# A change to a kernel

A Trainium2 kernel in raw Bass. Each change is traced through the code before it is run; then its result is given, and at the end why.

## The inputs

From the reference program:

~~~python
kernel_name = 'mk_xattn_ffn_d1_seqx_r4_3b887f'
~~~

The reference program's inputs, by name, type and shape:

~~~text
x: float32 [8, 512, 256]
ctx_1024: float32 [8, 1024, 256]
mask_BxS2_bf1: bool [8, 1024]
L0_xattn_Wq: float32 [1024, 256]
L0_xattn_Wkv: float32 [2048, 256]
L0_xattn_Wout: float32 [256, 1024]
L0_xattn_b_out: float32 [256]
L0_ffn_ln1_g: float32 [256]
L0_ffn_ln1_b: float32 [256]
L0_ffn_w1: float32 [1024, 256]
L0_ffn_b1: float32 [1024]
L0_ffn_ln2_g: float32 [1024]
L0_ffn_ln2_b: float32 [1024]
L0_ffn_w2: float32 [256, 1024]
L0_ffn_b2: float32 [256]
~~~

## The kernel

This version passes the check below. Parts that the changes do not touch are left out, as marked.

~~~python
from contextlib import ExitStack
import concourse.bass as bass
from concourse import mybir
ALU = mybir.AluOpType
ACT = mybir.ActivationFunctionType
F32 = mybir.dt.float32
F32R = mybir.dt.float32r
BF16 = mybir.dt.bfloat16
U8 = mybir.dt.uint8
P = 128
B, NQ, NKV, D = 8, 512, 1024, 256
HEADS, DH = 16, 64
QT = NQ // P
DC = D // P
QUAD = 4
PAIR = QUAD // 2
QUADS = HEADS // QUAD
STEPS = B * QUADS
SLOTS = QUAD * QT
KC = NKV // P
NH = NKV // 512
HID = 1024
HC = HID // P
EPS = 1e-5
# ... lines 25 to 42 left out
TILES_IN = [("xn", 0), ("xn", 1), ("ctx", 0), ("ctx", 1), ("ctx", 2), ("ctx", 3)]
RAW = 2
HALVES = 2
CHUNKS = D // DH
KEYS = 256
# ... lines 48 to 60 stand in the diff
    return not isinstance(at[0], int) or 0 <= step(at) + dn < STEPS
def wait(eng, sem, i, per, off):
    if isinstance(i, int) and per * i + off <= 0:
        return
    assert isinstance(i, int) or per + off > 0
# ... lines 66 to 79 left out
    eng.sem_inc(passed, 1)
def wait_for(eng, sem, count):
    if count > 0:
        eng.wait_ge(sem, count)
# ... lines 84 to 90 stand in the diff
    x = (s - lag) % SLOTS
    return (s - lag) // SLOTS, x // QT, x % QT
def run_loop(eng, body):
    for n in range(-1, STEPS + 2):
        body((n // QUADS, n % QUADS))
class Weights:
# ... lines 97 to 102 stand in the diff
    with ExitStack() as ctx:
        sb = lambda name, shape, dt=F32: ctx.enter_context(nc.sbuf_tensor(name, shape, dt))
        sem = lambda name: ctx.enter_context(nc.semaphore(name))
        rows, xn, yrow = sb("n_rows", [P, QT, D]), sb("n_xn", [P, QT, D]), sb("n_y", [P, QT, D])
        xnt = sb("n_xnt", [P, DC, NQ])
        bout, b2_row = sb("n_bout", [P, D]), sb("b2_row", [P, D])
        ident, ones, half = sb("n_ident", [P, P]), sb("n_ones", [P, P]), sb("n_half", [P, QT])
        stats, mv = sb("n_stats", [P, QT, 6]), sb("n_mv", [P, QT, 2])
        var, rstd = sb("n_var", [P, QT]), sb("n_rstd", [P, QT])
        w1_raw, w2_raw = sb("w1_raw", [P, DC * HID]), sb("w2_raw", [P, HC * D])
        above, below = sb("above", [P, HC * D]), sb("below", [P, HC * D])
        abs_part, w_scale, w_mean = sb("abs_part", [P, 2]), sb("w_scale", [P, 2]), weights.scale
        n2_sb, n2_cols = sb("n2_sb", [P, HC]), sb("n2_cols", [P, HC, P])
        b1_raw, b1_scaled, b1_hi = sb("b1_raw", [2, HID]), sb("b1_scaled", [2, HID]), sb("b1_hi", [2, HID], F32R)
        b1_parts, b1_made = sb("b1_parts", [2, HID], F32R), sem("b1_made")
        ps = ctx.enter_context(nc.psum_tensor("n_ps", [P, DC, NQ], F32))
# ... lines 119 to 121 left out
        stat, aggr, vared, rstded = sem("n_stat"), sem("n_aggr"), sem("n_vared"), sem("n_rstd_s")
# ... lines 123 to 126 left out
        with nc.Block() as block:
            @block.sync
            def _(sp):
                sp.dma_start(rows[:], x[0].rearrange("(t p) d -> p t d", p=P)).then_inc(loaded, 16)
# ... lines 131 to 133 left out
                for dst, src in ((b1_raw, b1), (b2_row, b2)):
                    sp.dma_start(dst[:], src.unsqueeze(0).partition_broadcast(dst.shape[0])).then_inc(vec_in, 16)
# ... lines 136 to 138 left out
                for t in range(HALVES):
                    for h in range(HALVES):
                        first = 0 if h == t else DC
                        sp.dma_start(xnT[0, t, :, first:first + DC],
                                     xnt[h * DH:(h + 1) * DH, :, t * TOKENS:(t + 1) * TOKENS]).then_inc(stored, 16)
                sp.wait_ge(b1_made, 1)
                sp.dma_start(b1_kept, b1_parts[:].bitcast(F32)).then_inc(stored, 16)
                sp.wait_ge(stored, 96)
            @block.gpsimd
            def _(pool):
                pool.dma_start(bout[:], b_out.unsqueeze(0).partition_broadcast(P)).then_inc(bias_in, 16)
                pool.memset(half[:], -0.5).then_inc(const, 1)
                pool.memset(ones[:], 1.0).then_inc(const, 1)
                pool.memset(ident[:], 0.0).then_inc(ident0, 1)
# ... lines 153 to 156 left out
                pool.wait_ge(vared, 1)
                pool.tensor_tensor(rstd[:], var[:], half[:], ALU.pow).then_inc(rstded, 1)
# ... lines 159 to 181 left out
            def _(act):
                for w, src, dst in ((1, w2_raw, below), (0, w1_raw, above)):
                    act.wait_ge(w_in[w], 16)
                    act.activation(dst[:], src[:], ACT.Abs, accum_out=abs_part[:, w:w + 1]).then_inc(absed, 1)
# ... lines 186 to 191 left out
                act.activation(xnt[:], ps[:], ACT.Copy).then_inc(copied, 1)
            @block.vector
            def _(dve):
# ... lines 195 to 203 left out
                dve.tensor_scalar(var[:], mv[:, :, 1], EPS, None, ALU.add).then_inc(vared, 1)
                dve.wait_ge(rstded, 1)
# ... lines 206 to 215 left out
                then(dve.tensor_scalar(w_mean[:], sum_ps[:, 0:2], 1.0 / (HID * D), 1e-5, ALU.mult, ALU.max))
                then(dve.reciprocal(w_scale[:], w_mean[:]))
                then(dve.reciprocal(w_mean[:], w_scale[:]))
                for w, src, t in ((1, w2_raw, weights.t2), (0, w1_raw, weights.t1)):
                    scale = w_scale[:, w:w + 1]
                    then(dve.tensor_scalar(above[:], src[:], scale, 0.5, ALU.mult, ALU.is_gt))
                    then(dve.tensor_scalar(below[:], src[:], scale, -0.5, ALU.mult, ALU.is_lt))
                    dve.tensor_tensor(t[:].rearrange("p c n -> p (c n)"), above[:], below[:], ALU.subtract)\
                        .then_inc(ternary, 1)
                    dve.wait_ge(ternary, 2 - w)
                dve.wait_ge(vec_in, 48)
                then(dve.tensor_scalar(b1_scaled[:], b1_raw[:], w_scale[0:2, 0:1], None, ALU.mult))
                then(dve.tensor_copy(b1_hi[:], b1_scaled[:]))
# ... lines 229 to 235 stand in the diff
def main_stage(nc, x, b_out, ctxT, mask, wq, wk, wv, wo, xnT, y, g1, n1, g2, weights, b1_kept, out):
    with ExitStack() as ctx:
        sb = lambda name, shape, dt=F32: ctx.enter_context(nc.sbuf_tensor(name, shape, dt))
        sem = lambda name: ctx.enter_context(nc.semaphore(name))
        raw_w = sb("raw_w", [P, 2, 512])
        wo_hi, wo_lo = (sb(f"wo_{x}", [P, PAIR, D], F32R) for x in ("hi", "lo"))
        v_sb = sb("v_sb", [P, 2, QUAD, KC, DH])
        probs = sb("probs", [P, 2 * QT, NKV])
        pt = sb("pt", [P, QT, 2, NQ])
        unit_raw = sb("unit_raw", [P, 2, 512])
        u_half, u_raw = sb("u_half", [P, NQ]), sb("u_raw", [P, PAIR, NQ])
        u_hi, u_lo = (sb(f"u_{x}", [P, PAIR, NQ], F32R) for x in ("hi", "lo"))
        y_sb = sb("y_sb", [P, QT, D])
        mask_raw = sb("mask_raw", [P, NKV], U8)
        mask_bias = sb("mask_bias", [P, 2, NKV], BF16)
        low = sb("low", [P, SLOTS])
        x_row, x_n, y_row, x_t = (sb(f"x_{n}", [P, D]) for n in ("row", "n", "y", "t"))
# ... lines 253 to 261 stand in the diff
        t_ps = ctx.enter_context(nc.psum_tensor("t_ps", [P, 2, NQ], F32))
        m_ps = ctx.enter_context(nc.psum_tensor("m_ps", [P, HALVES, 512], F32))
        early, late = ExitStack(), ctx.enter_context(ExitStack())
        sbe = lambda name, shape, dt=F32: early.enter_context(nc.sbuf_tensor(name, shape, dt))
        wq_both = sbe("wq_both", [P, HALVES, 2, DC, QUAD * DH], F32R)
        wq_hi, wq_lo = wq_both[:, :, 0], wq_both[:, :, 1]
        xn_hi, xn_lo = (sbe(f"xn_{x}", [P, CHUNKS, TOKENS], F32R) for x in ("hi", "lo"))
        wk_both = sbe("wk_both", [P, HALVES, 2, DC, QUAD * DH], F32R)
        wk_hi, wk_lo = wk_both[:, :, 0], wk_both[:, :, 1]
        raw_in = sbe("raw_in", [P, RAW, 512])
        ctx_hi, ctx_lo = (sbe(f"ctx_{x}", [P, KC // HALVES, CHUNKS, P], F32R) for x in ("hi", "lo"))
        wv_both = sbe("wv_both", [P, HALVES, 2, DC, QUAD * DH], F32R)
        wv_hi, wv_lo = wv_both[:, :, 0], wv_both[:, :, 1]
        q_both = sbe("q_both", [P, 2, PAIR, 2, NQ], F32R)
        q_hi, q_lo = q_both[:, 0], q_both[:, 1]
        k_hi, k_lo = (sbe(f"k_{x}", [P, QUAD, 512], F32R) for x in ("hi", "lo"))
# ... lines 278 to 284 stand in the diff
        out_sb = sbf("out_sb", [P, 2, QT, D])
        gn, gm = sbf("gn", [P, 2, HID]), sbf("gm", [P, 2, HID])
# ... lines 287 to 293 stand in the diff
        x_normed, y_added = sem("x_normed"), sem("y_added")
        tile_stored = sem("tile_stored")
        loaded = {w: sem(f"loaded_{w}") for w in WEIGHTS}
        piece_in = {(kind, m): sem(f"in_{kind}{m}") for kind, m in TILES_IN}
        split = {k: sem(f"split_{k}") for k in PIECES}
        tile_hi = {k: sem(f"tile_hi_{k}") for k in TILES_OF}
        tile_split = {(k, m): sem(f"tile_split_{k}{m}") for k, m in TILES_IN}
# ... lines 301 to 307 left out
        scored, masked, exped = sem("scored"), sem("masked"), sem("exped")
        inverted, normed = sem("inverted"), sem("normed")
        turned, taken = sem("turned"), [sem("taken_act"), sem("taken_dve")]
        pv = sem("pv")
        q_copied = [sem(f"q_copied{m}") for m in range(PAIR)]
        u_half_ready, u_ready = sem("u_half_ready"), sem("u_ready")
        mask_loaded, bias_ready = sem("mask_loaded"), sem("bias_ready")
# ... lines 315 to 325 stand in the diff
            for kind in kinds:
                eng.wait_ge(unit[kind], PER_QUAD[kind] * STEPS)
        def unit_to_evacuate(s):
            if (s - 1) % SLOTS not in UNITS:
# ... lines 330 to 332 left out
        def part(kind, m, k, q):
            if kind == "q":
                return q[:, m, 0].rearrange("p (t n) -> p t n", t=HALVES)
            return k[:, m // 2 * 2:m // 2 * 2 + 2, m % 2 * KEYS:(m % 2 + 1) * KEYS]
        def halves(tile):
            return tile if len(tile.shape) == 3 else tile.rearrange("p (t n) -> p t n", t=HALVES)
        block = ctx.enter_context(nc.Block())
        @block.sync
        def _(sp):
# ... lines 342 to 374 left out
            def load_tile_in(at, kind, m):
# ... lines 376 to 380 left out
                wait_batch(sp, tile_split[before, m0], at, 1, 2 if p >= RAW else 1)
                dst = raw_in[:, p % RAW]
                if kind == "xn" and m == 0:
                    wait_step(sp, tile_stored, at, 16 * 3, 16 * 3)
                if kind == "ctx":
                    sp.dma_start(dst, ctxT[of_batch(b), :, m].rearrange("o p n -> p (o n)")).then_inc(piece_in[kind, m], 16)
# ... lines 387 to 390 left out
            def load_tile(at):
                if valid(at, 1):
# ... lines 393 to 395 left out
                    rows = x.rearrange("b (t p) d -> (b t) p d", p=P)
# ... lines 397 to 403 left out
            def store_tile_of_xn(at):
                if valid(at, 1):
                    b, tile = at[0] + (at[1] + X_AHEAD) // QT, (at[1] + X_AHEAD) % QT
                    t, cols = tile // HALVES, slice(tile % HALVES * P, (tile % HALVES + 1) * P)
                    wait_step(sp, done["x"], at, 1, 2)
                    for h in range(HALVES):
                        first = 0 if h == t else DC
                        sp.dma_start(xnT[of_batch(b), t, :, first:first + DC, cols].rearrange("o p c q -> p (o c) q"),
                                     x_t[h * DH:(h + 1) * DH].rearrange("p (c q) -> p c q", c=DC)).then_inc(tile_stored, 16)
            def double_queries(at, dn, m):
                if not valid(at, dn):
                    return
                wait_step(sp, done["q"], at, PAIR, PAIR * dn + m + 1)
                for t in range(HALVES):
                    own, other = slice(t * DH, (t + 1) * DH), slice((1 - t) * DH, (2 - t) * DH)
                    sp.dma_start(q_both[own, :, m, 1].bitcast(F32), q_both[other, :, m, 0].bitcast(F32))\
# ... lines 420 to 426 stand in the diff
                sp.wait_ge(out_ready, QT * (b + 1))
                sp.dma_start(out[b].rearrange("(t p) d -> p t d", p=P), out_sb[:, b % 2]).then_inc(out_stored[b % 2], 16)
            def start_feed():
                units_are_over(sp, "q")
                for b in range(2):
                    load_y(b)
                units_are_over(sp, "k")
# ... lines 434 to 440 stand in the diff
                    start_feed()
                if step(at) > STEPS:
                    return
                for kind, m in TILES_IN[:RAW]:
# ... lines 445 to 474 left out
            sp.wait_ge(done["o"], 2 * STEPS)
            sp.dma_start(y[B - 1], y_sb[:]).then_inc(y_stored, 16)
            sp.wait_ge(y_stored, 16 * B)
            sp.wait_ge(tile_stored, 16 * 3 * STEPS)
# ... lines 479 to 482 left out
            for v in range(2):
                sp.wait_ge(out_stored[v], 16 * PAIRS)
        def operands(job):
# ... lines 486 to 490 left out
            return raw_w[:, WEIGHTS.index(kind) % 2].rearrange("p (c n) -> p c n", c=DC), hi[:], lo[:]
        def tile_operands(kind, m):
            src = raw_in[:, TILES_IN.index((kind, m)) % RAW]
            if kind == "ctx":
                return src.rearrange("p (c n) -> p c n", c=CHUNKS), ctx_hi[:, m], ctx_lo[:, m]
            return src.rearrange("p (c n) -> p c n", c=DC), xn_hi[:, DC * m:DC * (m + 1)], xn_lo[:, DC * m:DC * (m + 1)]
        def wait_split(eng, at, kind, dn, count):
            wait_step(eng, split[kind], at, 2 * PIECES[kind], count + 2 * PIECES[kind] * dn)
        def wait_tiles(eng, at, kind, dn, count):
            for m in range(count):
                wait_batch(eng, tile_split[kind, m], at, 1, 1 + (at[1] + dn) // QUADS)
        @block.gpsimd
        def _(pool):
            pool.memset(ident[:], 0.0).then_inc(ident0, 1)
            pool.wait_ge(ident0, 1)
# ... lines 506 to 534 stand in the diff
                    if x == 0:
                        units_are_over(pool, "kv")
                    pool.wait_ge(y_in_s[v], 16 * (x // TILES + 1))
                    wait_for(pool, out_ready, x - TILES + 1)
                    pool.tensor_tensor(yb[:, v, t], y_in[:, v, t], shift_row[:], ALU.add).then_inc(yb_ready, 1)
            def round_and_rest(at, kind, dn, m):
# ... lines 541 to 543 left out
                pool.tensor_scalar(hi, src, 1.0, 1.0, ALU.mult, ALU.mult).then_inc(split[kind], 1)
                if not is_first(at):
                    wait_split(pool, at, kind, dn, 2 * m + 1)
                    pool.tensor_tensor(lo, src, hi.bitcast(F32), ALU.subtract).then_inc(split[kind], 1)
# ... lines 548 to 552 left out
            def split_values(at, kind, dn, m):
                wait_step(pool, u_ready, at, QUAD, QUAD * dn + 2 * (m + 1))
                wait_step(pool, u_half_ready, at, QUAD, QUAD * dn + 2 * (m + 1))
                pool.tensor_tensor(u_raw[:, m], u_raw[:, m], u_half[:], ALU.add).then_inc(u_summed, 1)
# ... lines 557 to 560 left out
            def body(at):
                b, q = at
                for s in range(SLOTS):
                    if s in WEIGHT_SPLITS and has_job(at, *WEIGHT_SPLITS[s][:2]):
                        split_weights(at, *WEIGHT_SPLITS[s])
                    if s == 13 and q == QUADS - 1 and valid(at, 1):
                        wait_batch(pool, mask_loaded, at, 16, 32)
                        wait_step(pool, masked, at, SLOTS, 0)
                        pool.tensor_scalar(mask_bias[:, 0], mask_raw[:], -MASKED, MASKED, ALU.mult,
                                           ALU.add).then_inc(bias_ready, 1)
                    if s == 11 and q == 0 and valid(at, 0):
                        wait_step(pool, masked, at, SLOTS, 0)
                        pool.tensor_scalar(mask_bias[:, 1], mask_raw[:], -MASKED, MASKED, ALU.mult,
                                           ALU.add).then_inc(bias_ready, 1)
                    dn, g, j = at_lag(s, 1)
                    if valid(at, dn):
# ... lines 577 to 579 left out
                        pool.tensor_scalar(tile, tile, rinv[:, t:t + 1], 1.0, ALU.mult, ALU.mult).then_inc(normed, 1)
                    todo = unit_to_evacuate(s)
                    if todo and todo[0] in "kq" and valid(at, todo[1]):
                        kind, dn, m = todo
                        wait_step(pool, unit_hi[kind], at, PER_QUAD[kind], PER_QUAD[kind] * dn + m + 1)
                        pool.tensor_tensor(halves(part(kind, m, k_lo, q_lo)), halves(unit_raw[:, RING.index(UNITS[(s - 1) % SLOTS]) % 2]),
                                           halves(part(kind, m, k_hi, q_hi)).bitcast(F32), ALU.subtract)\
                            .then_inc(done[kind], 1)
                    if s in RESTS_BY_GPSIMD and takes_tiles(at) and not is_first(at):
# ... lines 589 to 591 left out
                        pool.tensor_tensor(lo, src, hi.bitcast(F32), ALU.subtract).then_inc(tile_split[kind, m], 1)
                    if s in VALUE_SPLITS and has_job(at, *VALUE_SPLITS[s][:2]):
                        split_values(at, *VALUE_SPLITS[s])
                    if s == X_VAR and valid(at, 1):
                        wait_step(pool, x_vared, at, 1, 2)
                        pool.tensor_tensor(x_rstd[:], x_var[:], half[:], ALU.pow).then_inc(x_rstded, 1)
                    if s == X_ADD and valid(at, 1):
                        if is_first(at):
# ... lines 600 to 607 stand in the diff
        @block.tensor
        def _(pe):
            def in_halves(hi, lo, at_hi, at_lo, out, rows_in, rows_with, start, stop):
                for w, v in ((hi, at_hi), (hi, at_lo), (lo, at_hi)):
                    first, final = start and w is hi and v is at_hi, stop and w is lo
                    for t in range(HALVES):
                        rows = slice(t * DH, (t + 1) * DH)
                        last = pe.matmul(out(t), rows_in(w[rows]), rows_with(v[rows]), start=first, stop=final)
                return last
            def project(kind, m):
                if kind == "k":
                    pair, sub = m // 2, m % 2
                    for c in range(CHUNKS):
                        last = in_halves(wk_hi, wk_lo, ctx_hi, ctx_lo,
                                         lambda t: m_ps[:, t, 0:KEYS].rearrange("p (a k) -> p a k", a=2),
# ... lines 623 to 640 left out
            def transpose_slot(at, dn, g, j):
# ... lines 642 to 645 left out
                for r in range(2):
                    for t in range(QT):
                        for h in range(2):
                            rows = slice(h * DH, (h + 1) * DH)
# ... lines 650 to 654 left out
            def score(at, s):
                g, j = s // QT, s % QT
                wait_step(pe, exped, at, SLOTS, s - 1)
# ... lines 658 to 668 left out
                last.then_inc(scored, 1)
# ... lines 670 to 715 left out
            def body(at):
                for s in range(SLOTS):
# ... lines 718 to 731 left out
                    if s == X_UNIT and valid(at, 1):
                        wait_step(pe, x_normed, at, 1, 2)
                        for c in range(DC):
                            last = pe.transpose(m_ps[:, 1, c * P:(c + 1) * P], x_n[:, c * P:(c + 1) * P], ident[:])
                        last.then_inc(unit["x"], 1)
                    if jv == QT - 1 and valid(at, dv):
                        values(at, dv, gv, turns)
# ... lines 739 to 744 stand in the diff
                        pe.wait_ge(o_copied, PER_QUAD["o"] * STEPS)
                        pe.wait_ge(o_half, PER_QUAD["o"] * STEPS)
# ... lines 747 to 753 stand in the diff
                    if x == 0:
                        pe.wait_ge(taken[0], STEPS * SLOTS)
# ... lines 756 to 778 stand in the diff
                        pe.wait_ge(taken[1], STEPS * SLOTS)
                    pe.wait_ge(g_lo, x + 1)
                    wait_for(pe, out_ready, x)
                    for c in range(HC):
                        pe.matmul(o_ps[:, 0:D], gt_hi[:, x % 2, c], t2[:, c], start=c == 0, stop=False)
                        last = pe.matmul(o_ps[:, 0:D], gt_lo[:, x % 2, c], t2[:, c], start=False, stop=c == HC - 1)
                    last.then_inc(down, 1)
            pe.wait_ge(ident_ready, 1)
            run_loop(pe, body)
            for f in FEED_LATER:
                feed(f)
        @block.scalar
        def _(act):
            def evacuate(at, s, kind, dn, m):
# ... lines 793 to 808 left out
                if kind == "o":
                    act.activation(unit_raw[:, place % 2], m_ps[:, 1], ACT.Copy).then_inc(o_copied, 1)
                else:
                    act.activation(halves(unit_raw[:, place % 2]), m_ps[:, :, 0:KEYS], ACT.Copy,
                                   scale=1.0 if kind == "k" else -DH ** -0.5).then_inc(freed[kind], 1)
            def round_unit(at, s, kind, dn, m):
                wait_step(act, freed[kind], at, PER_QUAD[kind], PER_QUAD[kind] * dn + m + 1)
                act.activation(part(kind, m, k_hi, q_hi), halves(unit_raw[:, RING.index(UNITS[(s - 1) % SLOTS]) % 2]),
                               ACT.Copy).then_inc(unit_hi[kind], 1)
            def round_tile(at, kind, m):
# ... lines 819 to 821 left out
                else:
                    wait_step(act, unit["k"], at, 4, 4 if m >= DC else 3)
                    wait_step(act, unit["v"], at, 4, m + 1)
                src, hi, lo = tile_operands(kind, m)
                act.activation(hi, src, ACT.Copy).then_inc(tile_hi[kind], 1)
            def take_chunk(at, dn, g, j):
                wait_step(act, turned, at, SLOTS, SLOTS * dn + QT * g + j + 1)
                wait_step(act, pv, at, SLOTS, SLOTS * dn + QT * g + j - 3)
                act.activation(pt[:, j, 0], t_ps[:, 0], ACT.Copy).then_inc(taken[0], 1)
            def body(at):
                for s in range(SLOTS):
                    du, gu, ju = at_lag(s, U_LAG)
                    if s == X_UNIT + 1 and valid(at, 1):
                        wait_step(act, unit["x"], at, 1, 2)
                        wait_step(act, tile_stored, at, 16 * 3, 16 * 3)
                        act.activation(x_t[:], m_ps[:, 1, 0:D], ACT.Copy).then_inc(done["x"], 1)
                    if ju == QT - 1 and valid(at, du):
# ... lines 839 to 841 left out
                        act.activation(u_half[own], m_ps[other, 0], ACT.Copy).then_inc(u_half_ready, 1)
# ... lines 843 to 850 left out
                    if valid(at, de):
# ... lines 852 to 855 left out
                        act.activation(probs[:, t % (2 * QT)], s_ps[:, t % 2], ACT.Exp, bias=low[:, t:t + 1],
                                       scale=-1.0, accum_out=rowsum[:, t:t + 1]).then_inc(exped, 1)
                    if todo and todo[0] in "kq" and valid(at, todo[1]):
                        round_unit(at, s, *todo)
                    for kind, m in TILE_SPLITS.get(s, []) if takes_tiles(at) else ():
# ... lines 861 to 882 stand in the diff
                        act.wait_ge(vec_in, 48)
                        units_are_over(act, "k")
                    act.wait_ge(h_turned, x + 1)
                    wait_for(act, h_lo, x - 1)
                    for c in range(DC):
# ... lines 888 to 900 stand in the diff
        @block.vector
        def _(dve):
            def add_output(at, s, dn, m, half):
                n = PER_QUAD["o"] * dn + m
                dst = y_sb[:, 2 * m:2 * m + 2].rearrange("p t d -> p (t d)")
                if half == 0:
# ... lines 907 to 909 left out
                    dve.tensor_tensor(dst, m_ps[:, 0], dst, ALU.add).then_inc(o_half, 1)
                else:
                    wait_step(dve, o_half, at, 2, n + 1)
                    wait_step(dve, o_copied, at, 2, n + 1)
                    dve.tensor_tensor(dst, unit_raw[:, RING.index(UNITS[(s - 1) % SLOTS]) % 2], dst, ALU.add)\
# ... lines 915 to 919 left out
            def body(at):
                for s in range(SLOTS):
                    if is_first(at) and s in WEIGHT_SPLITS and has_job(at, *WEIGHT_SPLITS[s][:2]):
# ... lines 923 to 925 left out
                        dve.tensor_tensor(lo, src, hi.bitcast(F32), ALU.subtract).then_inc(split[kind], 1)
                    du, gu, ju = at_lag(s, U_LAG)
                    if ju == QT - 1 and valid(at, du):
# ... lines 929 to 931 left out
                        dve.tensor_copy(u_raw[own, gu // 2], m_ps[own, 0]).then_inc(u_ready, 1)
# ... lines 933 to 939 left out
                    if valid(at, 0):
                        wait_step(dve, scored, at, SLOTS, s + 1)
# ... lines 942 to 944 left out
                        bias = mask_bias[:, at[1] // 2].rearrange("p (h k) -> p h k", h=NH)
# ... lines 946 to 949 left out
                    if valid(at, de):
                        t = QT * ge + je
                        wait_step(dve, exped, at, SLOTS, SLOTS * de + t + 1)
                        dve.reciprocal(rinv[:, t:t + 1], rowsum[:, t:t + 1]).then_inc(inverted, 1)
                    for rests in (RESTS_BY_VECTOR, RESTS_BY_GPSIMD) if is_first(at) else (RESTS_BY_VECTOR,):
                        if s in rests and takes_tiles(at):
# ... lines 956 to 958 left out
                            dve.tensor_tensor(lo, src, hi.bitcast(F32), ALU.subtract).then_inc(tile_split[kind, m], 1)
# ... lines 960 to 963 left out
                    if s == X_STATS and valid(at, 1):
                        wait_step(dve, x_in, at, 16, 32)
                        dve.bn_stats(x_stats[:], x_row[:]).then_inc(x_stat, 1)
                    if s == X_MEAN and valid(at, 1):
                        wait_step(dve, x_stat, at, 1, 2)
                        dve.bn_aggr(x_mv[:], x_stats[:]).then_inc(x_aggr, 1)
                    if s == X_VAR and valid(at, 1):
                        wait_step(dve, x_aggr, at, 1, 2)
                        dve.tensor_scalar(x_var[:], x_mv[:, 1:2], EPS, None, ALU.add).then_inc(x_vared, 1)
                    if s == X_NORM and valid(at, 1):
                        wait_step(dve, unit["x"], at, 1, 1)
# ... lines 975 to 1053 stand in the diff
def build(nc, x, ctxT, mask, wq, wk, wv, wo, b_out, g1, n1, w1T, b1, g2, n2, w2T, b2, out):
    xnT = nc.dram_tensor("xn_scratch", (B + 1, HALVES, DH, CHUNKS, TOKENS), F32, kind="Internal").ap()
    b1_kept = nc.dram_tensor("b1_scratch", (2, HID), F32, kind="Internal").ap()
    y = nc.dram_tensor("y_scratch", (B + 1, P, QT, D), F32, kind="Internal").ap()
    with ExitStack() as ctx:
        weights = Weights(lambda name, shape, dt=F32: ctx.enter_context(nc.sbuf_tensor(name, shape, dt)))
        first_stage(nc, x, b_out, w1T, w2T, b1, n2, b2, weights, xnT, y, b1_kept)
        main_stage(nc, x, b_out, ctxT, mask, wq, wk, wv, wo, xnT, y, g1, n1, g2, weights, b1_kept, out)
def lay_out(inputs):
    import numpy as np
    get = {k: np.asarray(v) for k, v in inputs.items()}
    inner = HEADS * DH
    cols = QUAD * DH
    def quads(w):
        return np.ascontiguousarray(w.reshape(QUADS, cols, DC, P).transpose(0, 3, 2, 1)).reshape(QUADS, P, DC * cols)
# ... lines 1069 to 1110 left out
~~~

## The check

Each version is built for the chip and then run in the instruction-level simulator with its race detector on. The run must end, and the outputs must be finite and agree with the reference within bounds. A version can fail by a data race, a semaphore race, a deadlock, NaN or inf, wrong values, a read of memory that it has not written, or a refusal by the build. The simulator fills memory that was never written with NaN and refuses most reads of bytes that still belong to an earlier tile. The race detector takes semaphore waits and drains, with what follows from them, as order. Queue order serves between TensorE's matmuls and transposes, except in the row-tile case below; on another engine it does not order a compute instruction's write after an earlier compute instruction's read, whatever the distance. It also counts as data races, when nothing orders them, two engines on one PSUM bank and 32-partition quadrant, reads included; two matmuls from different row tiles of one tiling mode into one bank and quadrant; and two Pool instructions in which different Q7 cores both read or both write the same 16 partitions, the cores being counted from each operand's start partition. A wait on an engine's compute instruction covers its earlier compute instructions. Most reads of SBUF or PSUM bytes last written under another tensor's name are refused, padding included.

## Change 1, to the kernel above

~~~diff
--- before.py
+++ after.py
@@ -48,13 +48,14 @@
 TOKENS = NQ // HALVES
 TILES = 2 * QT
 TILES_ALL = B * QT
-Y_LEAD, Z_LEAD, HN_LEAD, H_LEAD, PARTS_LEAD, YB_LEAD = 5, 4, 3, 2, 1, 3
-STATS_LAG, NORM_LAG, TURN_LAG, DOWN_LAG, OUT_LAG = 1, 2, 3, 4, 5
+Y_LEAD, HN_LEAD, YB_LEAD, H_LEAD = 4, 3, 3, 2
+TURN_LAG, DOWN_LAG, OUT_LAG = 2, 3, 3
 STORE_LAG = 3
 PAIRS = B // 2
-FEED_AT = {(STEPS - 1, 11): -5, (STEPS - 1, 13): -4, (STEPS, 1): -3, (STEPS, 5): -2, (STEPS, 6): -1, (STEPS, 7): 0,
-           (STEPS, 8): 1, (STEPS, 12): 2, (STEPS + 1, 0): 3}
-FEED_LATER = range(4, TILES_ALL + OUT_LAG)
+FEED_AT = {(STEPS - 1, 8): -4, (STEPS - 1, 12): -3, (STEPS, 5): -2, (STEPS, 6): -1, (STEPS, 9): 0,
+           (STEPS, 10): 1, (STEPS + 1, 0): 2}
+FEED_BESIDE_AT = {**{at: f for at, f in FEED_AT.items() if f != 1}, (STEPS, 13): 1}
+FEED_LATER = range(3, TILES_ALL + OUT_LAG)
 def step(at):
     return QUADS * at[0] + at[1]
 def valid(at, dn):
@@ -84,7 +85,7 @@
 def tile_ok(f, lag):
     return 0 <= f - lag < TILES_ALL
 def stats_ok(f):
-    return -Y_LEAD <= f < TILES_ALL + STATS_LAG
+    return -Y_LEAD <= f < TILES_ALL
 def stats_done(f):
     return f + Y_LEAD + 1
 def at_lag(s, lag):
@@ -97,6 +98,7 @@
     def __init__(self, sb):
         self.t1, self.t2 = sb("t1", [P, DC, HID], F32R), sb("t2", [P, HC, D], F32R)
         self.scale = sb("w_mean", [P, 2])
+        self.inv_sq = sb("w2_inv_sq", [P, 1])
         self.two_ones = sb("two_ones", [P, P], F32R)
         self.shift_row = sb("shift_row", [P, D])
 def first_stage(nc, x, b_out, w1T, w2T, b1, n2, b2, weights, xnT, y, b1_kept):
@@ -229,7 +231,9 @@
                 then(dve.tensor_tensor(b1_parts[:], b1_scaled[:], b1_hi[:].bitcast(F32), ALU.subtract))
                 dve.tensor_copy(b1_parts[0:1], b1_hi[0:1].bitcast(F32)).then_inc(b1_made, 1)
                 then(dve.tensor_scalar(weights.two_ones[:], ones[:], 0.0, None, ALU.mult))
-                dve.tensor_copy(weights.two_ones[0:2], ones[0:2])
+                for h in range(HALVES):
+                    dve.tensor_copy(weights.two_ones[h * DH:h * DH + 2], ones[h * DH:h * DH + 2])
+                dve.tensor_tensor(weights.inv_sq[:], w_scale[:, 1:2], w_scale[:, 1:2], ALU.mult)
                 dve.wait_ge(shifted, 1)
                 dve.scalar_tensor_tensor(weights.shift_row[:], n2_ps[:, 0:D], w_mean[:, 1:2], b2_row[:],
                                          ALU.mult, ALU.add)
@@ -253,9 +257,9 @@
         bout, half = sb("bout", [P, D]), sb("half", [P, 1])
         x_stats, x_mv, x_var, x_rstd = sb("x_stats", [P, 6]), sb("x_mv", [P, 2]), sb("x_var", [P, 1]), sb("x_rstd", [P, 1])
         t1, t2, shift_row = weights.t1, weights.t2, weights.shift_row
-        half4, g1_sb, n1_sb = sb("half4", [P, QT]), sb("g1_sb", [P, DC]), sb("n1_sb", [P, DC])
-        g_stats, y_stats, z_stats = sb("g_stats", [P, 2, 2, 6]), sb("y_stats", [P, 2, 6]), sb("z_stats", [P, 2, 6])
-        mv, var, rstd, gbias = sb("f_mv", [P, 2, 3, 2]), sb("f_var", [P, 2, 3]), sb("f_rstd", [P, 2, 3]), sb("gbias", [P, 2])
+        half2, g1_sb, n1_sb = sb("half2", [P, 2]), sb("g1_sb", [P, DC]), sb("n1_sb", [P, DC])
+        g_stats, y_stats = sb("g_stats", [P, 2, 2, 6]), sb("y_stats", [P, 2, 6])
+        mv, var, rstd, neg_mean = sb("f_mv", [P, 2, 2, 2]), sb("f_var", [P, 2, 2]), sb("f_rstd", [P, 4, 2]), sb("neg_mean", [P, 2])
         rowsum, rinv = sb("rowsum", [P, SLOTS]), sb("rinv", [P, SLOTS])
         ident = sb("ident", [P, P])
         s_ps = ctx.enter_context(nc.psum_tensor("s_ps", [P, 2, NH, 512], F32))
@@ -278,7 +282,7 @@
         early.close()
         sbf = lambda name, shape, dt=F32: late.enter_context(nc.sbuf_tensor(name, shape, dt))
         y_in = sbf("y_in", [P, 2, QT, D])
-        z, hn, ht_hi, ht_lo = sbf("z", [P, 2, D]), sbf("hn", [P, 2, D]), sbf("ht_hi", [P, 2, DC, P], F32R), sbf("ht_lo", [P, 2, DC, P], F32R)
+        hn, ht_hi, ht_lo = sbf("hn", [P, 4, D]), sbf("ht_hi", [P, 2, DC, P], F32R), sbf("ht_lo", [P, 2, DC, P], F32R)
         g2_row, ht = sbf("g2_row", [P, HID]), sbf("ht", [P, 4, DC, P])
         b1_parts = sbf("b1_parts_f", [P, HID], F32R)
         act_out, yb = sbf("act_out", [P, 2, HID]), sbf("yb", [P, 2, QT, D])
@@ -287,7 +291,9 @@
         gt_hi, gt_lo = sbf("gt_hi", [P, 2, HC, P], F32R), sbf("gt_lo", [P, 2, HC, P], F32R)
         f_ps = s_ps[:].rearrange("p r h n -> p r (h n)")
         h_ps, o_ps = t_ps[:, 0], t_ps[:, 1]
-        g_ps = m_ps[:].rearrange("p t (c q) -> p (t c) q", q=P)
+        g_ps = m_ps[:].rearrange("p h (c q) -> p h c q", q=DH)
+        def by_token_half(tile):
+            return tile.rearrange("p c (h q) -> p h c q", h=HALVES)
         ident0, ident_ready = sem("ident0"), sem("ident_ready")
         bout_in, half_set, x_in = sem("bout_in"), sem("half_set"), sem("x_in")
         x_stat, x_aggr, x_vared, x_rstded = sem("x_stat"), sem("x_aggr"), sem("x_vared"), sem("x_rstded")
@@ -315,11 +321,11 @@
         y_loaded, y_stored = sem("y_loaded"), sem("y_stored")
         vec_in, y_in_s, b1_in = sem("f_vec_in"), [sem("y_in_s0"), sem("y_in_s1")], sem("b1_in")
         b1_zeroed = sem("b1_zeroed")
-        half4_set, mv_set = sem("half4_set"), sem("mv_set")
-        z_ready, hn_ready, yb_ready = sem("z_ready"), sem("hn_ready"), sem("yb_ready")
+        half2_set, mv_set = sem("half2_set"), sem("mv_set")
+        hn_ready, yb_ready = sem("hn_ready"), sem("yb_ready")
         stat, aggr, vared, rstded = sem("f_stat"), sem("f_aggr"), sem("f_vared"), sem("f_rstded")
         h_turned, h_taken, h_hi, h_lo = sem("h_turned"), sem("h_taken"), sem("h_hi"), sem("h_lo")
-        up, gelued, gbiased = sem("up"), sem("gelued"), sem("gbiased")
+        up, gelued, negated = sem("up"), sem("gelued"), sem("negated")
         gn_ready, gm_ready, g_turned, g_hi, g_lo = (sem(n) for n in ("gn_ready", "gm_ready", "g_turned", "g_hi", "g_lo"))
         down, out_ready, out_stored = sem("down"), sem("out_ready"), [sem("out_stored0"), sem("out_stored1")]
         def units_are_over(eng, kinds):
@@ -420,7 +426,7 @@
                         .then_inc(q_copied[m], 16)
             def load_y(b):
                 if b >= 2:
-                    sp.wait_ge(z_ready, QT * (b - 1))
+                    sp.wait_ge(hn_ready, QT * (b - 1))
                     sp.wait_ge(yb_ready, QT * (b - 1))
                 sp.dma_start(y_in[:, b % 2], y[b]).then_inc(y_in_s[b % 2], 16)
             def store_out(b):
@@ -434,7 +440,8 @@
                 for dst, src in ((g1_sb[:], g1), (n1_sb[:], n1), (g2_row[:], g2.unsqueeze(0).partition_broadcast(P))):
                     sp.dma_start(dst, src).then_inc(vec_in, 16)
                 sp.wait_ge(b1_zeroed, 1)
-                sp.dma_start(b1_parts[0:2].bitcast(F32), b1_kept).then_inc(b1_in, 16)
+                for h in range(HALVES):
+                    sp.dma_start(b1_parts[h * DH:h * DH + 2].bitcast(F32), b1_kept).then_inc(b1_in, 16)
             def body(at):
                 b, q = at
                 if step(at) == STEPS:
@@ -506,29 +513,28 @@
             pool.affine_select(out=ident[:], in_=ident[:], compare_op=ALU.not_equal, fill=1.0, base=0,
                                pattern=[[-1, P]], channel_multiplier=1).then_inc(ident_ready, 1)
             pool.memset(half[:], -0.5).then_inc(half_set, 1)
-            pool.memset(half4[:], -0.5).then_inc(half4_set, 1)
+            pool.memset(half2[:], -0.5).then_inc(half2_set, 1)
             pool.wait_ge(half_set, 1)
             def feed(f):
-                if tile_ok(f, NORM_LAG):
-                    k = f - NORM_LAG + 1
-                    if k == 1:
+                if f == -Y_LEAD:
+                    pool.wait_ge(half2_set, 1)
+                    for kind, m in TILES_IN:
+                        pool.wait_ge(tile_split[kind, m], B)
+                    pool.tensor_scalar(b1_parts[:], mask_raw[:], 0.0, 0.0, ALU.mult, ALU.mult).then_inc(b1_zeroed, 1)
+                if tile_ok(f, 0):
+                    if f == 0:
                         pool.wait_ge(vec_in, 48)
-                    pool.wait_ge(gn_ready, k)
-                    wait_for(pool, g_turned, k - 2)
-                    pool.tensor_tensor(gm[:, (k - 1) % 2], gn[:, (k - 1) % 2], g2_row[:], ALU.mult).then_inc(gm_ready, 1)
-                if stats_ok(f):
-                    if f == -Y_LEAD:
-                        pool.wait_ge(half4_set, 1)
-                        for kind, m in TILES_IN:
-                            pool.wait_ge(tile_split[kind, m], B)
-                        pool.tensor_scalar(b1_parts[:], mask_raw[:], 0.0, 0.0, ALU.mult, ALU.mult).then_inc(b1_zeroed, 1)
-                    pool.wait_ge(vared, stats_done(f))
-                    pool.tensor_tensor(rstd[:, f % 2], var[:, f % 2], half4[:, 0:3], ALU.pow).then_inc(rstded, 1)
-                if tile_ok(f, -PARTS_LEAD):
-                    x = f + PARTS_LEAD
+                    pool.wait_ge(gn_ready, f + 1)
+                    wait_for(pool, g_turned, f - 1)
+                    pool.tensor_tensor(gm[:, f % 2], gn[:, f % 2], g2_row[:], ALU.mult).then_inc(gm_ready, 1)
+                if tile_ok(f, -H_LEAD):
+                    x = f + H_LEAD
                     pool.wait_ge(h_hi, x + 1)
                     pool.tensor_tensor(ht_lo[:, x % 2], ht[:, x % 2], ht_hi[:, x % 2].bitcast(F32),
                                        ALU.subtract).then_inc(h_lo, 1)
+                if stats_ok(f):
+                    pool.wait_ge(vared, stats_done(f))
+                    pool.tensor_tensor(rstd[:, f % 4], var[:, f % 2], half2[:], ALU.pow).then_inc(rstded, 1)
                 if tile_ok(f, -YB_LEAD):
                     x = f + YB_LEAD
                     v, t = x // QT % 2, x % QT
@@ -600,8 +606,8 @@
                             pool.wait_ge(bout_in, 16)
                         wait_step(pool, tile_stored, at, 16 * 3, 16 * 3)
                         pool.tensor_tensor(y_row[:], x_row[:], bout[:], ALU.add).then_inc(y_added, 1)
-                    if (step(at), s) in FEED_AT:
-                        feed(FEED_AT[step(at), s])
+                    if (step(at), s) in FEED_BESIDE_AT:
+                        feed(FEED_BESIDE_AT[step(at), s])
             run_loop(pool, body)
             for f in FEED_LATER:
                 feed(f)
@@ -739,6 +745,23 @@
                     if (step(at), s) in FEED_AT:
                         feed(FEED_AT[step(at), s])
             def feed(f):
+                if tile_ok(f, 0):
+                    if f == 0:
+                        pe.wait_ge(exped, STEPS * SLOTS)
+                        pe.wait_ge(b1_in, 32)
+                    wait_for(pe, gelued, f - 1)
+                    for h in range(HALVES):
+                        rows = slice(h * DH, (h + 1) * DH)
+                        pe.matmul(f_ps[:, f % 2, h * 512:(h + 1) * 512], weights.two_ones[rows],
+                                  b1_parts[rows, h * 512:(h + 1) * 512], start=True, stop=False)
+                    pe.wait_ge(h_lo, f + 1)
+                    for c in range(DC):
+                        for part_of_h in (ht_hi, ht_lo):
+                            for h in range(HALVES):
+                                last = pe.matmul(f_ps[:, f % 2, h * 512:(h + 1) * 512], part_of_h[:, f % 2, c],
+                                                 t1[:, c, h * 512:(h + 1) * 512], start=False,
+                                                 stop=c == DC - 1 and part_of_h is ht_lo)
+                    last.then_inc(up, 1)
                 if tile_ok(f, TURN_LAG):
                     x = f - TURN_LAG
                     if x == 0:
@@ -747,7 +770,9 @@
                     pe.wait_ge(gm_ready, x + 1)
                     wait_for(pe, g_lo, x)
                     for c in range(HC):
-                        last = pe.transpose(g_ps[:, c], gm[:, x % 2, c * P:(c + 1) * P], ident[:])
+                        for h in range(HALVES):
+                            rows = slice(h * DH, (h + 1) * DH)
+                            last = pe.transpose(g_ps[:, h, c], gm[rows, x % 2, c * P:(c + 1) * P], ident[rows, rows])
                     last.then_inc(g_turned, 1)
                 if tile_ok(f, -H_LEAD):
                     x = f + H_LEAD
@@ -756,23 +781,8 @@
                     pe.wait_ge(hn_ready, x + 1)
                     wait_for(pe, h_taken, x)
                     for c in range(DC):
-                        last = pe.transpose(h_ps[:, c * P:(c + 1) * P], hn[:, x % 2, c * P:(c + 1) * P], ident[:])
+                        last = pe.transpose(h_ps[:, c * P:(c + 1) * P], hn[:, x % 4, c * P:(c + 1) * P], ident[:])
                     last.then_inc(h_turned, 1)
-                if tile_ok(f, 0):
-                    if f == 0:
-                        pe.wait_ge(exped, STEPS * SLOTS)
-                        pe.wait_ge(b1_in, 16)
-                    pe.wait_ge(h_lo, f + 1)
-                    wait_for(pe, gelued, f - 1)
-                    for c in range(DC):
-                        for part_of_h in (ht_hi, ht_lo):
-                            for h in range(2):
-                                pe.matmul(f_ps[:, f % 2, h * 512:(h + 1) * 512], part_of_h[:, f % 2, c],
-                                          t1[:, c, h * 512:(h + 1) * 512], start=c == 0 and part_of_h is ht_hi, stop=False)
-                    for h in range(2):
-                        last = pe.matmul(f_ps[:, f % 2, h * 512:(h + 1) * 512], weights.two_ones[:],
-                                         b1_parts[:, h * 512:(h + 1) * 512], start=False, stop=True)
-                    last.then_inc(up, 1)
                 if tile_ok(f, DOWN_LAG):
                     x = f - DOWN_LAG
                     if x == 0:
@@ -861,22 +871,16 @@
                         round_tile(at, kind, m)
                     if burst and valid(at, dt):
                         take_chunk(at, dt, gt, jt)
-                    if (step(at), s) in FEED_AT:
-                        feed(FEED_AT[step(at), s])
+                    if (step(at), s) in FEED_BESIDE_AT:
+                        feed(FEED_BESIDE_AT[step(at), s])
             def feed(f):
-                if tile_ok(f, NORM_LAG):
-                    x = f - NORM_LAG
-                    if x == 0:
-                        act.wait_ge(scored, STEPS * SLOTS)
-                    act.wait_ge(gbiased, x + 1)
-                    wait_for(act, gm_ready, x - 1)
-                    act.activation(gn[:, x % 2], act_out[:, x % 2], ACT.Identity, bias=gbias[:, x % 2:x % 2 + 1],
-                                   scale=rstd[:, (f - 1) % 2, 0:1]).then_inc(gn_ready, 1)
-                if tile_ok(f, TURN_LAG):
-                    x = f - TURN_LAG
-                    act.wait_ge(g_turned, x + 1)
-                    wait_for(act, down, x - 1)
-                    act.activation(gt_hi[:, x % 2], g_ps, ACT.Copy).then_inc(g_hi, 1)
+                if tile_ok(f, 0):
+                    if f == 0:
+                        units_are_over(act, "kv")
+                    wait_for(act, gn_ready, f - 1)
+                    act.wait_ge(up, f + 1)
+                    act.activation(act_out[:, f % 2], f_ps[:, f % 2], ACT.Gelu,
+                                   scale=weights.scale[:, 0:1]).then_inc(gelued, 1)
                 if tile_ok(f, -H_LEAD):
                     x = f + H_LEAD
                     if x == 0:
@@ -888,13 +892,16 @@
                         last = act.activation(ht[:, x % 2, c], h_ps[:, c * P:(c + 1) * P], ACT.Identity,
                                               bias=n1_sb[:, c:c + 1], scale=g1_sb[:, c:c + 1])
                     last.then_inc(h_taken, 1)
+                if tile_ok(f, TURN_LAG):
+                    x = f - TURN_LAG
+                    act.wait_ge(g_turned, x + 1)
+                    wait_for(act, down, x - 1)
+                    act.activation(by_token_half(gt_hi[:, x % 2]), g_ps, ACT.Copy).then_inc(g_hi, 1)
                 if tile_ok(f, 0):
-                    if f == 0:
-                        units_are_over(act, "kv")
-                    wait_for(act, gn_ready, f - 1)
-                    act.wait_ge(up, f + 1)
-                    act.activation(act_out[:, f % 2], f_ps[:, f % 2], ACT.Gelu,
-                                   scale=weights.scale[:, 0:1]).then_inc(gelued, 1)
+                    act.wait_ge(negated, f + 1)
+                    wait_for(act, gm_ready, f - 1)
+                    act.activation(gn[:, f % 2], act_out[:, f % 2], ACT.Identity, bias=neg_mean[:, f % 2:f % 2 + 1],
+                                   scale=1.0).then_inc(gn_ready, 1)
             run_loop(act, body)
             for f in FEED_LATER:
                 feed(f)
@@ -975,79 +982,67 @@
                         wait_step(dve, x_rstded, at, 1, 2)
                         dve.tensor_scalar(x_n[:], x_row[:], x_mv[:, 0:1], x_rstd[:, 0:1],
                                           ALU.subtract, ALU.mult).then_inc(x_normed, 1)
-                    if (step(at), s) in FEED_AT:
-                        feed(FEED_AT[step(at), s])
-            def normalize(dst, rows, f, kind):
-                q = (f - 1) % 2
-                return dve.tensor_scalar(dst, rows, mv[:, q, kind, 0:1], rstd[:, q, kind:kind + 1],
-                                         ALU.subtract, ALU.mult)
+                    if (step(at), s) in FEED_BESIDE_AT:
+                        feed(FEED_BESIDE_AT[step(at), s])
             def feed(f):
                 q = f % 2
                 if f == -Y_LEAD:
                     dve.memset(mv[:], 1.0).then_inc(mv_set, 1)
                     dve.wait_ge(mv_set, 1)
-                if tile_ok(f, OUT_LAG):
-                    x = f - OUT_LAG
-                    v, t = x // QT % 2, x % QT
-                    dve.wait_ge(down, x + 1)
-                    dve.wait_ge(yb_ready, x + 1)
-                    if x == 0:
-                        units_are_over(dve, "v")
-                    if t == 0:
-                        wait_for(dve, out_stored[v], 16 * (x // TILES))
-                    dve.scalar_tensor_tensor(out_sb[:, v, t], o_ps[:, 0:D], weights.scale[:, 1:2], yb[:, v, t],
-                                             ALU.mult, ALU.add).then_inc(out_ready, 1)
-                if stats_ok(f - 1):
-                    dve.wait_ge(rstded, stats_done(f - 1))
-                if tile_ok(f, -Z_LEAD):
-                    x = f + Z_LEAD
-                    if x == 0:
-                        units_are_over(dve, "q")
-                    wait_for(dve, hn_ready, x - 1)
-                    normalize(z[:, x % 2], y_in[:, x // QT % 2, x % QT], f, 1).then_inc(z_ready, 1)
-                if tile_ok(f, -HN_LEAD):
-                    x = f + HN_LEAD
-                    wait_for(dve, h_turned, x - 1)
-                    normalize(hn[:, x % 2], z[:, x % 2], f, 2).then_inc(hn_ready, 1)
-                if tile_ok(f, -PARTS_LEAD):
-                    x = f + PARTS_LEAD
-                    dve.wait_ge(h_taken, x + 1)
-                    wait_for(dve, up, x - 1)
-                    dve.tensor_copy(ht_hi[:, x % 2], ht[:, x % 2]).then_inc(h_hi, 1)
                 if stats_ok(f):
                     if tile_ok(f, -Y_LEAD):
                         x = f + Y_LEAD
                         v = x // QT % 2
                         dve.wait_ge(y_in_s[v], 16 * (x // TILES + 1))
                         last = dve.bn_stats(y_stats[:, q], y_in[:, v, x % QT])
-                    if tile_ok(f, -Z_LEAD):
-                        dve.wait_ge(z_ready, f + Z_LEAD + 1)
-                        last = dve.bn_stats(z_stats[:, q], z[:, (f + Z_LEAD) % 2])
-                    if tile_ok(f, STATS_LAG):
-                        dve.wait_ge(gelued, f - STATS_LAG + 1)
+                    if tile_ok(f, 0):
+                        dve.wait_ge(gelued, f + 1)
                         for h in range(2):
-                            last = dve.bn_stats(g_stats[:, q, h], act_out[:, (f - STATS_LAG) % 2, h * 512:(h + 1) * 512])
+                            last = dve.bn_stats(g_stats[:, q, h], act_out[:, f % 2, h * 512:(h + 1) * 512])
                     last.then_inc(stat, 1)
                     dve.wait_ge(stat, stats_done(f))
-                    if tile_ok(f, STATS_LAG):
+                    if tile_ok(f, 0):
                         last = dve.bn_aggr(mv[:, q, 0], g_stats[:, q])
                     if tile_ok(f, -Y_LEAD):
                         last = dve.bn_aggr(mv[:, q, 1], y_stats[:, q])
-                    if tile_ok(f, -Z_LEAD):
-                        last = dve.bn_aggr(mv[:, q, 2], z_stats[:, q])
                     last.then_inc(aggr, 1)
                     dve.wait_ge(aggr, stats_done(f))
-                    dve.tensor_scalar(var[:, q], mv[:, q, :, 1], EPS, None, ALU.add).then_inc(vared, 1)
+                    if tile_ok(f, 0):
+                        wait_for(dve, gn_ready, f - 1)
+                        dve.tensor_scalar(neg_mean[:, q:q + 1], mv[:, q, 0, 0:1], -1.0, None, ALU.mult).then_inc(negated, 1)
+                    dve.tensor_scalar(var[:, q, 0:1], mv[:, q, 0, 1:2], EPS, weights.inv_sq[:, 0:1], ALU.add, ALU.mult)
+                    dve.tensor_scalar(var[:, q, 1:2], mv[:, q, 1, 1:2], 1.0 + EPS, EPS * EPS, ALU.mult,
+                                      ALU.add).then_inc(vared, 1)
                 if tile_ok(f, TURN_LAG):
                     x = f - TURN_LAG
                     dve.wait_ge(g_hi, x + 1)
-                    dve.tensor_tensor(gt_lo[:, x % 2], g_ps, gt_hi[:, x % 2].bitcast(F32),
+                    dve.tensor_tensor(by_token_half(gt_lo[:, x % 2]), g_ps, by_token_half(gt_hi[:, x % 2].bitcast(F32)),
                                       ALU.subtract).then_inc(g_lo, 1)
-                if tile_ok(f, STATS_LAG):
-                    r = (f - STATS_LAG) % 2
-                    dve.wait_ge(rstded, stats_done(f))
-                    dve.scalar_tensor_tensor(gbias[:, r:r + 1], mv[:, q, 0, 0:1], -1.0, rstd[:, q, 0:1],
-                                             ALU.mult, ALU.mult).then_inc(gbiased, 1)
+                if tile_ok(f, -H_LEAD):
+                    x = f + H_LEAD
+                    dve.wait_ge(h_taken, x + 1)
+                    wait_for(dve, up, x - 1)
+                    dve.tensor_copy(ht_hi[:, x % 2], ht[:, x % 2]).then_inc(h_hi, 1)
+                if tile_ok(f, -HN_LEAD):
+                    x = f + HN_LEAD
+                    if x == 0:
+                        units_are_over(dve, "q")
+                    dve.wait_ge(rstded, stats_done(f - 1))
+                    wait_for(dve, h_turned, x - 3)
+                    dve.tensor_scalar(hn[:, x % 4], y_in[:, x // QT % 2, x % QT], mv[:, (f - 1) % 2, 1, 0:1],
+                                      rstd[:, (f - 1) % 4, 1:2], ALU.subtract, ALU.mult).then_inc(hn_ready, 1)
+                if tile_ok(f, OUT_LAG):
+                    x = f - OUT_LAG
+                    v, t = x // QT % 2, x % QT
+                    dve.wait_ge(down, x + 1)
+                    dve.wait_ge(yb_ready, x + 1)
+                    dve.wait_ge(rstded, stats_done(x))
+                    if x == 0:
+                        units_are_over(dve, "v")
+                    if t == 0:
+                        wait_for(dve, out_stored[v], 16 * (x // TILES))
+                    dve.scalar_tensor_tensor(out_sb[:, v, t], o_ps[:, 0:D], rstd[:, x % 4, 0:1], yb[:, v, t],
+                                             ALU.mult, ALU.add).then_inc(out_ready, 1)
             run_loop(dve, body)
             for f in FEED_LATER:
                 feed(f)
~~~

### Trace

1. Hunks in order.
 - Constants: the leads and lags shrink, `FEED_AT` moves, and `FEED_BESIDE_AT` puts f=1 at (32,13) for GpSimd, ScalarE and VectorE.
 - `stats_ok` now ends at f=31.
 - `Weights`: adds `inv_sq`. `two_ones` and `b1_parts` gain rows 64-65.
 - Tiles: `z` and `z_stats` go. `hn` gets 4 slots, `f_rstd` is [P,4,2], `f_var` is [P,2,2], `f_mv` is [P,2,2,2], and `neg_mean` is new.
 - `g_ps` is viewed as bank h, chunk c, 64 tokens.
 - Semaphores: `z_ready` and `gbiased` go, `negated` is new, and `b1_in` reaches 32.
 - GpSimd feed: order is now gm, ht_lo, pow, yb.
 - TensorE feed: the bias matmuls come first, by row halves. The transposes into `g_ps` are by row halves.
 - ScalarE feed: Gelu, ht, gt_hi, gn. The wait on `scored` goes.
 - VectorE feed: stats, gt_lo, ht_hi, hn, out. The unconditional wait on `rstded` goes.

2. Values. `hn` becomes (y-mean)·(var(1+EPS)+EPS²)^-0.5. The two old norms give rstd_y·(var/(var+EPS)+EPS)^-0.5, which is the same quantity. For the second norm, `gn` is act-mean. `rstd[...,0]` is ((var+EPS)·inv_sq)^-0.5, that is rstd·w_mean, since `inv_sq` is `w_scale` squared. The output multiplies by it after the product with `t2`. The algebra agrees.

3. Late tiles over early ones. `y_in` is 8 KiB over `wq_both`, also 8 KiB. `hn` 4 + `ht_hi` 2 + `ht_lo` 2 = 8 KiB, the same as the old z+hn+ht sum, so later offsets stay. `gn` and `gm` (16 KiB) lie over `q_both`. Is the removed `scored` wait missed? ScalarE's feed(0) has waited `up` ≥ 1. That increment comes from a TensorE matmul issued after every score, and a wait on it covers the earlier ones. Closed. `hn` still has `units_are_over(dve, "q")` at x=0.

4. TensorE row tiles. Bias matmul h reads rows 64h to 64h+63 and writes columns of bank h, so the two row tiles never share a bank. The next matmuls use all 128 rows, another tiling mode. `g_ps[:, h, c]` puts row half h in bank h of `m_ps`, 8·64 = 512 columns, and `ident[rows, rows]` starts at the same partition. `start=True` on the bias clears each bank once per tile and later matmuls add. `b1_in` 32 is the full count of both DMAs. `two_ones` rows 0-1 and 64-65 are written after the awaited zeroing. This is in order.

5. Deadlock, early trips. f=0: TensorE `up` 1 needs h_lo 1 (GpSimd feed -2). Gelu(0) follows, then VectorE stats, `negated`, and gn. f=1 on TensorE at (32,10) needs h_lo 2, hn_ready 4 (VectorE feed 0) and h_taken 3 (ScalarE feed 0), so it needs nothing that sits at (32,13).
 Middle trip f=10: TensorE waits gelued 9, h_lo 11, gm_ready 9, g_lo 8. All come from feeds up to 9. No cycle shows. SP's step-31 body is left out, so whether it always reaches step 32 while VectorE waits at (31,8) cannot be read.

6. Slot reuse, steady state.
 - `hn[x%4]`: `wait_for(dve, h_turned, x - 3)` covers tile x-4.
 - `neg_mean[q]`: `gn_ready` f-1 covers tile f-2.
 - `act_out`: gn_ready f-1, after `negated`, covers both its readers.
 - `gn`: gm_ready f-1.
 - `mv[q]`: rewritten by `bn_aggr` after the wait on `stat`, whose increment follows the earlier VectorE reads.
 - `rstd[f%4]`: GpSimd waits `vared` f+5, issued after VectorE's output read of tile f-4 in feed f-1.

7. What remains is `var`. VectorE writes `var[:, q, 0:1]` and `var[:, q, 1:2]` in feed f. GpSimd reads `var[:, f % 2]` in pow(f) and increments `rstded` to f+5. So feed f's write must follow pow(f-2), `rstded` ≥ f+3. Which wait gives that?
 The old code waited `rstded` in every feed with `stats_ok(f - 1)`. Now `dve.wait_ge(rstded, stats_done(f - 1))` stands inside `if tile_ok(f, -HN_LEAD)`, that is, f+3 < 32, so f ≤ 28.
 - f=-2 (slot 0): feed -3 waited rstded 1, which is pow(-4). Ordered.
 - f=10: feed 9 waited rstded 13, pow(8). Ordered.
 - f=29 (slot 1): feed 28 waited 32, pow(27). Ordered.
 - f=30 (slot 0): needs rstded 33, pow(28). Feed 29 has x=32 in the hn block, so it is skipped. Its output block has x=26 and waits `stats_done(26)` = 31. VectorE's highest wait so far is 32.

8. Can another chain order pow(28) before feed 30's write? GpSimd feed 28 runs gm(28), ht_lo(30), pow(28), yb(31). Only a wait on something at or after pow(28) helps: rstded 33, yb_ready 32, gm_ready 30 or h_lo 32.
 - VectorE before the write in feed 30: gelued 31, stat, aggr, gn_ready 29.
 - gelued 31 comes after ScalarE's up 31 and gn_ready 29. ScalarE's feed 29 waited h_lo 30 and gm_ready 28.
 - up 31 comes from TensorE feed 30, which at its head waits gelued 29 and h_lo 31. h_lo 31 is ht_lo(30), issued just before pow(28), so it does not cover it. TensorE's feed 29 had gm_ready 28, hn_ready 32, g_lo 27, out_ready 26.
 - gn_ready 29 rests on negated 29 and gm_ready 27.
 - VectorE's feed 29 had h_taken 32, g_hi 28, down 27, yb_ready 27.
 None reaches past ht_lo(30). TensorE first meets h_lo 32 in feed 31, and ScalarE meets gm_ready 30 there, too late.
 So GpSimd's pow(28) read of `var[:, 0]` and VectorE's write of `var[:, 0]` in feed 30 are unordered. Feed 31 against pow(29) on slot 1 has the same shape: h_lo 32 precedes pow(29), and feed 30's output waits only rstded 32.

9. Operands: `inv_sq` is a [P,1] F32 scalar in SBUF, and the pow has three [P,2] operands. `mv` is filled with 1.0 before any partial use, so no unwritten read appears.

10. Weighing. Values, banks, overlays and early waits hold on the printed lines. The one fault is the narrowed `rstded` wait: in the last two statistics feeds the rewriting of `var` has no order after GpSimd's read two feeds earlier. On the chip the read would usually be long over, but a detector that goes by semaphores would report it. The left-out SP lines leave a small deadlock risk. The forecast is a data race on `f_var` at feed 30.

Verdict before the run: it fails with a data race (chance of passing: 8 in 100).

### Result

The version failed with a data race.

~~~text
RaceCondition: Single-core race (core 0)
WRITE(f_var) without proper synchronization with prior op READ(f_var) which is Pool instruction #1394, but this WRITE is only synchronized with Pool instructions through #1393.
Prior Instruction I-4491 :  PL TensorTensor wait:S[f_vared]>=33 out=[dt.float32@f_rstd_set:[[8, 128], [1, 2]]] in=[dt.float32@f_var_set:[[4, 128], [1, 2]], dt.float32@half2_set:[[2, 128], [1, 2]]] op=AluOpType.pow  update:S[f_rstded]++1
Current Instruction I-41525 : DVE TensorScalarPtr out=[dt.float32@f_var_set:[[4, 128], [1, 1]]] in=[dt.float32@f_mv_set+1:[[8, 128], [1, 1]], 0.00001, dt.float32@w2_inv_sq_set:[[1, 128], [1, 1]]] op0=AluOpType.add reverse0=False op1=AluOpType.mult reverse1=False apply_transpose=False is_tensor_scalar_addr=False is_scalar_tensor_tensor=False is_tensor_tensor_scan=False negate_second_output=False 
~~~

## Trying a fix

Steps 7 and 8 found this fault. The read waiting `f_vared` >= 33 is pow(28), Pool #1394; the unordered `f_var` write, taking `w2_inv_sq`, is feed 30's. Order through #1393 fits `ht_lo(30)`. The repair can supply `rstded` 33 there, and 34 in feed 31.

~~~diff
--- before.py
+++ after.py
@@ -1011,4 +1011,5 @@
                         wait_for(dve, gn_ready, f - 1)
                         dve.tensor_scalar(neg_mean[:, q:q + 1], mv[:, q, 0, 0:1], -1.0, None, ALU.mult).then_inc(negated, 1)
+                    wait_for(dve, rstded, stats_done(f - 2))
                     dve.tensor_scalar(var[:, q, 0:1], mv[:, q, 0, 1:2], EPS, weights.inv_sq[:, 0:1], ALU.add, ALU.mult)
                     dve.tensor_scalar(var[:, q, 1:2], mv[:, q, 1, 1:2], 1.0 + EPS, EPS * EPS, ALU.mult,
~~~

In feed f the new wait asks for f+3, exactly the count of pow(f-2), so both writes of `var` follow the read two feeds earlier; f=-4 and f=-3 skip it. GpSimd's feed f-2 needs nothing from VectorE's feed f, so no cycle should arise, and 33 and 34 stay below the total of 36. The remaining risk is a second fault in the last feeds, which the first report hid; the printed lines show none. Chance of passing: 86 in 100.

The patched version passed the check.

The run confirms that the printed kernel passes the simulator's check with the added wait; the patched version was not run on a chip. The patch cures the fault. From feed -2 to feed 29 earlier waits already cover the count, so the line adds order in feeds 30 and 31, where the writes of `var` now follow the pow two feeds back; `bn_stats` and `bn_aggr` stand before the line and do not wait for it. The rest of the change stays.

## Why change 1 failed

The rule is the check's: a write after another engine's read needs an order made by semaphores. For `var`, feed f's write must be ordered after pow(f-2), by `rstded` at `stats_done(f - 2)` or by the semaphore of a later GpSimd instruction. The earlier kernel had that from its wait under `if stats_ok(f - 1)`, which ran in every statistics feed after the first.

The Trainium skill's big-picture page says that engines run in parallel and synchronize only through semaphores, so a chip lacks this order too; whether the overwrite would ever overtake the read there is not run.

The trace in hindsight. Steps 7 and 8 decided it: the wait skipped after f = 28, and the search of the chains. One phrase in step 1 is false: "The unconditional wait on `rstded` goes". That wait stood under `if stats_ok(f - 1)`, as step 7 itself says.

The deadlock doubt in step 5 rested on left-out SP lines; the patched version, which adds one wait, settles it for the simulator. Step 8 also named feed 31 against pow(29). The message does not reach that pair, and the repair's line orders it as well.

To carry over. When a wait moves from a general guard into a narrower one, list every buffer that it protected, and run the trips in which the narrow guard is false while the writes go on.
